# A change to a kernel

A Trainium2 kernel in raw Bass. Each change is traced through the code before it is run; then its result is given, and at the end why.

## The inputs

From the reference program:

~~~python
kernel_name = 'mk_conv_preact_d2_conv_nchw256_r2_3f93f1'
~~~

The reference program's inputs, by name, type and shape:

~~~text
x: float32 [2, 128, 32, 32]
L0_conv_Wq: float32 [8, 16, 16]
L0_conv_bq: float32 [8, 16]
L0_conv_Wk: float32 [8, 16, 16]
L0_conv_bk: float32 [8, 16]
L0_conv_Wv: float32 [8, 16, 16]
L0_conv_bv: float32 [8, 16]
L0_conv_Wp: float32 [8, 16, 16]
L0_conv_bp: float32 [8, 16]
L1_conv_conv_w: float32 [128, 1, 7, 7]
L1_conv_conv_b: float32 [128]
L1_conv_ln_g: float32 [128]
L1_conv_ln_b: float32 [128]
L1_conv_w1: float32 [128, 512]
L1_conv_b1: float32 [512]
L1_conv_w2: float32 [512, 128]
L1_conv_b2: float32 [128]
~~~

## The kernel

This version passes the check below. Parts that the changes do not touch are left out, as marked.

~~~python
from contextlib import ExitStack
import concourse.bass as bass
from concourse import mybir
F32 = mybir.dt.float32
BF16 = mybir.dt.bfloat16
ACT = mybir.ActivationFunctionType
ALU = mybir.AluOpType
AX = mybir.AxisListType
P = 128
B = 2
HEADS, D = 8, 16
SIDE = 32
N = SIDE * SIDE
T = B * HEADS
NT = N // P
HALF = N // 2
PARTS = 3
STACK = 6 * D
ROWS = STACK + PARTS
Q_ORDER = (0, 1, 2, 0, 1, 0)
K_ORDER = (0, 0, 0, 1, 1, 2)
SCALE = float(D) ** -0.5
VW = 32
PR = 4
KS = 7
PAD = KS // 2
WIDE = SIDE + 2 * PAD
PADDED = WIDE * WIDE
SHIFTS = 4
CG = P // SHIFTS
GROUPS = P // CG
SPAN = 2
TAPS = GROUPS * KS * SPAN
HID = 4 * P
FC = HID // P
PE_ROWS = (4, 4)
DVE_TAPS = (12, 12)
POOL_TAPS = tuple(KS * KS - KS * PE_ROWS[b] - DVE_TAPS[b] for b in range(B))
PIECES = ((0, 0, N), (1, 0, HALF), (1, HALF, N))
TOP = SIDE // 2 + PAD
GN_EPS = 1e-5
LN_EPS = 1e-6
(C_WQ, C_WK, C_WV, C_WP, C_ID, C_CENTRE, C_GROUP, C_MEAN, C_ONES, C_MASK) = range(0, 10 * P, P)
C_TAPS = C_MASK + CG
C_CONV = C_TAPS + TAPS
C_COLS = C_CONV + KS * KS
(V_BQ, V_BK, V_BP, V_CB, V_G, V_B, V_B2, V_B1) = range(C_COLS, C_COLS + 8)
C_END = V_B1 + FC
FINISH = HEADS + 1
OT_AT = 128
LAG = 3
def maxima_plan():
    tiles = [(s, i) for s in range(T) for i in range(NT)]
    first = [tiles.pop(0) for _ in range(2 * NT - LAG)]
    counts = [[1] * NT for _ in range(T)]
    counts[FINISH] = [1] * LAG + [0, 0, 1, 2, 1]
    for t in range(FINISH + 1, FINISH + 5):
        counts[t][NT - 1] = 2
    return first, [[[tiles.pop(0) for _ in range(n) if tiles] for n in head] for head in counts]
def turned(t):
    return LAG + 3 if t == FINISH + 1 else LAG + 2
def build(nc, x, wpack, bvrow, ones3, w1, w2, out):
    parts_dram = nc.dram_tensor("parts_dram", (2, B, PARTS, HEADS, D, N), BF16, kind="Internal").ap()
    pad_dram = nc.dram_tensor("pad_dram", (B, P, PADDED + SHIFTS), F32, kind="Internal").ap()
    first_tiles, plan = maxima_plan()
    with ExitStack() as ctx:
        def sb(name, shape, dt=F32):
            return ctx.enter_context(nc.sbuf_tensor(name, shape, dt))
        def sem(name):
            return ctx.enter_context(nc.semaphore(name))
# ... lines 71 to 75 left out
        part = sb("part", [P, 2, PARTS, N], BF16)
        qs = sb("qs", [P, T * N], BF16)
        ks = sb("ks", [P, T * N], BF16)
        va = sb("va", [P, T * NT * VW])
        pr = sb("pr", [P, PR, N])
        mx = sb("mx", [P, 2, NT])
        mres = sb("mres", [P, 2, NT])
        mlast = sb("mlast", [P, 2, NT])
        mparts = sb("mparts", [P, 2, PARTS * NT], BF16)
        mrows = sb("mrows", [PARTS * NT, 2, P], BF16)
        idb = sb("idb", [P, P], BF16)
        u = sb("u", [P, 2, 2 * P])
        rden = sb("rden", [P, 2, 4, 2])
        ot = sb("ot", [P, NT, T * D])
        oc = sb("oc", [P, B, N])
        x1 = xs
        xpad = sb("xpad", [P, PADDED + SHIFTS])
        xr = sb("xr", [P, GROUPS, PADDED + SHIFTS])
        wt = sb("wt", [P, TAPS, CG])
        gn_tiles = [[sb(f"gn{k}_{n}", [P, m]) for n, m in (("stats", 12), ("chan", 2), ("dev", 1), ("spread", 1), ("vareps", 1), ("rstd", 1), ("mean", 1))]
                    for k in range(2 * B)]
        vareps = sb("vareps", [P, len(PIECES), NT])
        rstd = sb("rstd", [P, len(PIECES), NT])
        zeros = sb("zeros", [P, NT])
        power = sb("power", [P, NT])
        loaded = sb("loaded", [P, 1])
        warm = sb("warm", [P, HALF], BF16)
        b1s = sb("b1s", [P, FC])
        w1s = sb("w1s", [P, HID])
        w1g = sb("w1g", [P, HID])
        w2s = sb("w2s", [P, FC, P])
        ps = ctx.enter_context(nc.psum_tensor("ps", [P, 8, HALF], F32))
        sm = [ps[:, 2 * i:2 * i + 2, :].rearrange("p a n -> p (a n)") for i in range(2)]
        st = [ps[:, 4 + i, :] for i in range(2)]
        pv = ps[:, 6, :]
        mi = ps[:, 7, :]
        mt = mi[0:PARTS * NT, 0:P // 2].bitcast(BF16)
        otp = mi[:, OT_AT:OT_AT + 2 * P].rearrange("p (k q v) -> p q k v", q=4, v=VW)
        spare = qs[:, 0:HEADS * N].bitcast(F32)
        acc = [spare[:, b * N:(b + 1) * N] for b in range(B)]
        acc_pool = spare[:, 2 * N:3 * N]
        product = spare[:, 3 * N:4 * N]
        y = [rest[:, b, :] for b in range(B)]
        whole = part[:, :, :, :].rearrange("p i n c -> p (i n c)").bitcast(F32)
        yc = [whole[:, b * N:(b + 1) * N] for b in range(B)]
        sq = y
        yn = xn
        diag = whole[:, B * N:(B + 1) * N]
        hid = [ks[:, 0:HEADS * N].bitcast(F32).rearrange("p (f n) -> p f n", f=FC), pr]
        fin = [oc[:, b, :] for b in range(B)]
        lower = ps[:, 4:6, :].rearrange("p a n -> p (a n)")
        conv_out = sm[0]
        centred = sm[1]
        mlp_out = lower
        def var_out(k):
            return sm[0][:, 0:NT] if k == 0 else pv[:, NT * k:NT * k + tiles(k)]
        def scale_out(k):
            return sm[1] if k == 0 else mi
        def tiles(k):
            return (PIECES[k][2] - PIECES[k][1]) // P
        ident = w[:, C_ID:C_ID + P]
        centre = w[:, C_CENTRE:C_CENTRE + P]
        group = w[:, C_GROUP:C_GROUP + P]
        ones = w[:, C_ONES:C_ONES + P]
        spreadm = ones
        def vec(c, n=1):
            return w[:, c:c + n]
        def image(tile):
            return tile.rearrange("p (a c) -> p a c", c=SIDE)
        def window(k, tap):
            _, lo, hi = PIECES[k]
            dy, dx = tap // KS, tap % KS
            return xpad[:, 0:PADDED].rearrange("p (a c) -> p a c", c=WIDE)[
                :, lo // SIDE + dy:hi // SIDE + dy, dx:dx + SIDE]
        def weight(tap):
            return w[:, C_CONV + tap:C_CONV + tap + 1]
        made = {}
        def S(name, b=None):
            full = name if b is None else f"{name}_{b}"
            if full not in made:
                made[full] = sem(full)
            return made[full]
        s_ready = sem("s_ready")
        max_done = sem("max_done")
        m_step = sem("m_step")
        mt_ready = sem("mt_ready")
# ... lines 162 to 171 left out
        def later(t, n):
            return not isinstance(t, int) or t >= n
        def gn_stats(v, n, source, arrived):
            stats, chan, _, _, _, _, _ = gn_tiles[n]
            for c in range(2):
                v.wait_ge(*arrived(c))
                nc.vector.bn_stats(stats[:, 6 * c:6 * c + 6],
                                   source[:, c * HALF:(c + 1) * HALF]).then_inc(S("gn_stats"), 1)
            v.wait_ge(S("gn_stats"), 2 * n + 2)
            nc.vector.bn_aggr(chan[:, :], stats[:, :]).then_inc(S("gn_chan"), 1)
        def gn_spread(v, n):
            _, chan, dev, spread, _, _, mean = gn_tiles[n]
            v.wait_ge(S("gn_mean"), n + 1)
            v.wait_ge(S("gn_chan"), n + 1)
            nc.vector.tensor_copy(mean[:, :], mi[:, 2 * n:2 * n + 1]).then_inc(S("gn_mean2"), 1)
            v.wait_ge(S("gn_mean2"), n + 1)
            nc.vector.tensor_tensor(dev[:, :], chan[:, 0:1], mean[:, :], ALU.subtract).then_inc(S("gn_dev"), 1)
            v.wait_ge(S("gn_dev"), n + 1)
            nc.vector.scalar_tensor_tensor(out=spread[:, :], in0=dev[:, :], scalar=dev[:, 0:1], in1=chan[:, 1:2],
                                           op0=ALU.mult, op1=ALU.add).then_inc(S("gn_spread"), 1)
        def gn_vareps(v, n):
            v.wait_ge(S("gn_var"), n + 1)
            nc.vector.tensor_scalar(gn_tiles[n][4][:, :], mi[:, 2 * n + 1:2 * n + 2], GN_EPS, None, ALU.add)\
                .then_inc(S("gn_ve"), 1)
        def gn_apply(v, n, source, dest, done):
            rs, mean = gn_tiles[n][5:7]
            v.wait_ge(S("gn_rstd"), n + 1)
            if len(dest.shape) == 2:
                nc.vector.tensor_scalar(dest, source, mean[:, 0:1], rs[:, 0:1],
                                        ALU.subtract, ALU.mult).then_inc(done, 1)
            else:
                for c in range(2):
                    rows = slice(c * SIDE // 2, (c + 1) * SIDE // 2)
                    nc.vector.tensor_scalar(dest[:, rows, :], image(source)[:, rows, :], mean[:, 0:1], rs[:, 0:1],
                                            ALU.subtract, ALU.mult).then_inc(done, 1)
        def gn_pe_mean(t, n):
            t.wait_ge(S("gn_chan"), n + 1)
            nc.tensor.matmul(mi[:, 2 * n:2 * n + 1], group, gn_tiles[n][1][:, 0:1], start=True, stop=True)\
                .then_inc(S("gn_mean"), 1)
        def gn_pe_var(t, n):
            t.wait_ge(S("gn_spread"), n + 1)
            nc.tensor.matmul(mi[:, 2 * n + 1:2 * n + 2], group, gn_tiles[n][3][:, :], start=True, stop=True)\
                .then_inc(S("gn_var"), 1)
        def gn_pool(g, n):
            ve, rs = gn_tiles[n][4:6]
            g.wait_ge(S("gn_ve"), n + 1)
            nc.gpsimd.tensor_tensor(rs[:, :], ve[:, :], power[:, 0:1], ALU.pow).then_inc(S("gn_rstd"), 1)
        @block.sync
        def _(sp):
            def send_parts(b, n):
                for i in range(2):
                    sp.wait_ge(S(f"part{i}{n}", b), 1)
                    sp.dma_start(parts_dram[i, b, n].rearrange("h d n -> (h d) n"),
                                 part[:, i, n, :]).then_inc(S(f"sent{i}{n}", b), 16)
            def fetch_stack(b, n, lo, hi, done):
                for i, (order, dst) in enumerate(((Q_ORDER, qs), (K_ORDER, ks))):
                    sp.wait_ge(S(f"sent{i}{n}", b), 16)
                    for g in range(STACK // D):
                        if order[g] == n:
                            sp.dma_start(
                                dst[g * D:(g + 1) * D, (b * HEADS + lo) * N:(b * HEADS + hi) * N]
                                .rearrange("d (h n) -> d h n", n=N),
                                parts_dram[i, b, n, lo:hi].rearrange("h d n -> d h n")).then_inc(done, 16)
# ... lines 235 to 249 left out
            def row_max(s, r):
                sp.wait_ge(mt_done, s + 1)
                sp.dma_start(qs[STACK:ROWS, bass.ds(s * N, N)].rearrange("r (i p) -> r i p", p=P),
                             mrows[:, r, :]).then_inc(s_mrow[r], 16)
# ... lines 254 to 285 left out
            for k, (b, lo, hi) in enumerate(PIECES):
                sp.wait_ge(S("fin", k), 1)
                sp.dma_start(out[b][:, lo:hi], fin[b][:, lo:hi]).then_inc(S("out"), 16)
            sp.wait_ge(S("out"), 16 * len(PIECES))
        @block.gpsimd
        def _(g):
            nc.gpsimd.memset(power[:, :], -0.5).then_inc(S("power"), 1)
            nc.gpsimd.memset(zeros[:, :], 0.0).then_inc(S("power"), 1)
            nc.gpsimd.memset(warm[:, :], 0.0).then_inc(S("warm"), 1)
            nc.gpsimd.memset(va[:, :], 0.0).then_inc(S("va0"), 1)
            g.wait_ge(S("va0"), 1)
            nc.gpsimd.memset(va[:, :].rearrange("p (t v) -> p t v", v=VW)[:, :, D:D + 1], 1.0).then_inc(S("va0"), 1)
            g.wait_ge(S("power"), 2)
            g.wait_ge(S("w"), 16)
            nc.gpsimd.tensor_copy(idb[:, :], ident).then_inc(S("idb"), 1)
            gn_pool(g, 0)
            gn_pool(g, 1)
            nc.gpsimd.memset(xpad[:, :], 0.0).then_inc(S("xpad0"), 1)
            nc.gpsimd.tensor_tensor(
                wt[:, :, :], w[:, C_TAPS:C_CONV].rearrange("p (m a) -> p m a", a=1).broadcast_to([P, TAPS, CG]),
                w[:, C_MASK:C_MASK + CG].rearrange("p (a c) -> p a c", a=1).broadcast_to([P, TAPS, CG]),
                ALU.mult).then_inc(S("wt"), 1)
            def split_max(s, r):
                if later(s, 2):
                    g.wait_ge(mt_ready, s - 1)
                g.wait_ge(max_done, NT * s + NT)
                hi, mid, lo = (mparts[:, r, n * NT:(n + 1) * NT] for n in range(PARTS))
                nc.gpsimd.tensor_tensor(hi, zeros[:, :], mx[:, r, :], ALU.subtract).then_inc(m_step, 1)
                g.wait_ge(m_step, 5 * s + 1)
                nc.gpsimd.tensor_tensor(mres[:, r, :], mx[:, r, :], hi, ALU.add).then_inc(m_step, 1)
                g.wait_ge(m_step, 5 * s + 2)
                nc.gpsimd.tensor_tensor(mid, zeros[:, :], mres[:, r, :], ALU.subtract).then_inc(m_step, 1)
                g.wait_ge(m_step, 5 * s + 3)
                nc.gpsimd.tensor_tensor(mlast[:, r, :], mres[:, r, :], mid, ALU.add).then_inc(m_step, 1)
                g.wait_ge(m_step, 5 * s + 4)
                nc.gpsimd.tensor_tensor(lo, zeros[:, :], mlast[:, r, :], ALU.subtract).then_inc(m_step, 1)
            split_max(0, 0)
            split_max(1, 1)
            def conv_taps(lo, hi):
                for k in range(lo, min(hi, POOL_TAPS[0])):
                    tap = KS * PE_ROWS[0] + DVE_TAPS[0] + k
                    if k == 0:
                        g.wait_ge(S("xpad", 0), 2)
                        nc.gpsimd.tensor_scalar(image(acc_pool), window(0, tap), weight(tap), 0.0, ALU.mult, ALU.add)\
                            .then_inc(S("pool_tap", 0), 1)
                    else:
                        g.wait_ge(S("pool_tap", 0), k)
                        nc.gpsimd.tensor_scalar(image(product), window(0, tap), weight(tap), 0.0, ALU.mult, ALU.add)\
                            .then_inc(S("pool_product"), 1)
                        g.wait_ge(S("pool_product"), k)
                        nc.gpsimd.tensor_tensor(acc_pool, acc_pool, product, ALU.add).then_inc(S("pool_tap", 0), 1)
            def add_products(h, lo, hi):
                for k in range(max(lo, 1), min(hi, POOL_TAPS[1])):
                    m = (POOL_TAPS[1] - 1) * h + k - 1
                    g.wait_ge(S("act_product"), POOL_TAPS[1] * h + k + 1)
                    if m:
                        g.wait_ge(S("pool_tap", 1), m)
                    half = acc_pool[:, h * HALF:(h + 1) * HALF]
                    nc.gpsimd.tensor_tensor(half, half, product[:, m % 2 * HALF:(m % 2 + 1) * HALF], ALU.add)\
                        .then_inc(S("pool_tap", 1), 1)
            def ln_pow(k):
                g.wait_ge(S("ln_ve", k), 1)
                nc.gpsimd.tensor_tensor(rstd[:, k, 0:tiles(k)], vareps[:, k, 0:tiles(k)], power[:, 0:tiles(k)],
                                        ALU.pow).then_inc(S("ln_rstd", k), 1)
            with g.Fori(1, (FINISH + 1) // 2 + 1) as pair:
                split_max(2 * pair, 0)
                split_max(2 * pair + 1, 1)
            gn_pool(g, B)
            split_max(FINISH + 3, 0)
            conv_taps(0, 2)
            for s in range(FINISH + 4, T):
                split_max(s, s % 2)
                conv_taps(3 * (s - FINISH - 4) + 2, 3 * (s - FINISH - 4) + 5)
            conv_taps(3 * (T - FINISH - 4) + 2, POOL_TAPS[0])
            ln_pow(0)
            gn_pool(g, B + 1)
            add_products(0, 0, POOL_TAPS[1])
            add_products(1, 0, 4)
            ln_pow(1)
            add_products(1, 4, POOL_TAPS[1])
            ln_pow(2)
        @block.scalar
        def _(a):
            a.wait_ge(S("power"), 2)
            nc.scalar.activation(loaded[:, :], zeros[:, 0:1], ACT.Exp).then_inc(S("loaded"), 1)
            a.wait_ge(S("w"), 16)
            a.wait_ge(S("va0"), 2)
            for b in range(B):
                for i in range(2):
                    a.wait_ge(S(f"proj{i}", b), 1)
                    if b:
                        a.wait_ge(S(f"sent{i}0", b - 1), 16)
                    nc.scalar.activation(part[:, i, 0, :], sm[i], ACT.Identity, bias=vec(V_BQ + i)).then_inc(S(f"part{i}0", b), 1)
                    if b:
                        a.wait_ge(S(f"part{i}2", b - 1), 1)
                        nc.scalar.activation(rest[:, i, :], sm[i], ACT.Identity, bias=vec(V_BQ + i))\
                            .then_inc(S(f"copied{i}"), 1)
                a.wait_ge(S("projv", b), 1)
                for c in range(2):
                    for j in range(4):
                        last = nc.scalar.activation(
                            va[:, :].rearrange("p (t j v) -> p j t v", j=NT, v=VW)
                            [:, 4 * c + j, b * HEADS:(b + 1) * HEADS, 0:D],
                            st[c][:, j * P:(j + 1) * P].rearrange("p (h d) -> p h d", d=D), ACT.Copy)
                last.then_inc(S("va", b), 1)
            def copy_max(s, r):
                a.wait_ge(mt_ready, s + 1)
                if later(s, 2):
                    a.wait_ge(s_mrow[r], (s - r) * 8)
                nc.scalar.activation(mrows[:, r, :], mt, ACT.Copy).then_inc(mt_done, 1)
            def copy_u(t, r):
                a.wait_ge(pv_done, NT * t + NT)
                if later(t, 2):
                    a.wait_ge(ot_ready, t - 1)
                nc.scalar.activation(u[:, r, :], pv[:, 0:2 * P], ACT.Copy).then_inc(u_ready, 1)
            def head(t, r, turn=LAG + 2, also={}):
                for j in range(NT):
                    for c in range(2):
                        a.wait_ge(st_ready, 2 * NT * t + (2 * j + c + 1))
                        if c == 0 and not (isinstance(t, int) and NT * t + j < PR):
                            a.wait_ge(pv_done, NT * t + (j - PR + 1))
                        nc.scalar.activation(pr[:, j % PR, c * HALF:(c + 1) * HALF], st[c], ACT.Exp,
                                             scale=SCALE).then_inc(exp_done, 1)
                    if j == 0 and later(t, 1):
                        copy_u(t - 1, 1 - r)
# ... lines 411 to 414 left out
            def copy_oc():
                a.wait_ge(S("ot_T", 0), 1)
                nc.scalar.activation(oc[:, 0, :], sm[0], ACT.Copy).then_inc(S("oc", 0), 1)
            copy_max(0, 0)
            head(0, 0)
# ... lines 420 to 425 left out
            def ln_square(k):
                b, lo, hi = PIECES[k]
                a.wait_ge(S("centred", k), 1)
                nc.scalar.activation(sq[b][:, lo:hi], centred[:, lo:hi], ACT.Square).then_inc(S("sq", k), 1)
                nc.scalar.activation(yc[b][:, lo:hi], centred[:, lo:hi], ACT.Copy).then_inc(S("yc", k), 1)
            def gelus(k, first=0, end=FC):
                b, lo, hi = PIECES[k]
                for f in range(first, end):
                    a.wait_ge(S("hid"), FC * k + f + 1)
                    a.wait_ge(S("b1"), 1)
                    nc.scalar.activation(hid[b][:, f, lo:hi], sm[f % 2][:, lo:hi], ACT.Gelu,
                                         bias=b1s[:, f:f + 1]).then_inc(S("gelu"), 1)
# ... lines 438 to 454 left out
            a.wait_ge(S("ot_T", 1), 1)
            nc.scalar.activation(oc[:, 1, 0:HALF], lower[:, 0:HALF], ACT.Copy).then_inc(S("oc", 1), 1)
            gelus(0)
            products(0, 0, POOL_TAPS[1])
# ... lines 459 to 466 left out
        def _(v):
            def split_rest(i):
                v.wait_ge(S(f"proj{i}", 0), 1)
                v.wait_ge(S(f"part{i}0", 0), 1)
                nc.vector.scalar_tensor_tensor(out=rest[:, i, :], in0=sm[i], scalar=vec(V_BQ + i),
                                               in1=part[:, i, 0, :], op0=ALU.add, op1=ALU.subtract)\
                    .then_inc(S(f"rest{i}", 0), 1)
            def split_copied(i):
                v.wait_ge(S(f"copied{i}"), 1)
                v.wait_ge(S(f"part{i}0", 1), 1)
                nc.vector.tensor_tensor(rest[:, i, :], rest[:, i, :], part[:, i, 0, :], ALU.subtract)\
                    .then_inc(S(f"rest{i}", 1), 1)
            def split_mid(b, i):
                v.wait_ge(S(f"rest{i}", b), 1)
                if b:
                    v.wait_ge(S(f"sent{i}1", b - 1), 16)
                nc.vector.tensor_copy(part[:, i, 1, :], rest[:, i, :]).then_inc(S(f"part{i}1", b), 1)
            def split_low(b, i):
                v.wait_ge(S(f"part{i}1", b), 1)
                if b:
                    v.wait_ge(S(f"sent{i}2", b - 1), 16)
                nc.vector.tensor_tensor(part[:, i, 2, :], rest[:, i, :], part[:, i, 1, :], ALU.subtract)\
                    .then_inc(S(f"part{i}2", b), 1)
# ... lines 490 to 507 left out
            def maxima(s, r, i):
                v.wait_ge(s_ready, NT * s + (i + 1))
                if i == 0 and later(s, 2):
                    v.wait_ge(m_step, 5 * s - 5)
                nc.vector.tensor_reduce(mx[:, r, i:i + 1], sm[i % 2], AX.X, ALU.max).then_inc(max_done, 1)
            def normalise(t, r):
                v.wait_ge(ot_ready, t + 1)
                nc.vector.reciprocal(rden[:, r, :, :], otp[:, :, :, D]).then_inc(rd_ready, 1)
                v.wait_ge(rd_ready, t + 1)
                nc.vector.tensor_tensor(
                    ot[:, :, bass.ds(t * D, D)].rearrange("p (q k) d -> p q k d", k=2),
                    otp[:, :, :, 0:D],
                    rden[:, r, :, :].rearrange("p q (k a) -> p q k a", a=1).broadcast_to([P, 4, 2, D]), ALU.mult).then_inc(ot_done, 1)
            def head(t, r, also={}):
                for i in range(NT):
# ... lines 523 to 525 left out
                    elif i < LAG:
                        maxima(t + 1, 1 - r, NT - LAG + i)
                    else:
                        maxima(t + 2, r, i - LAG)
                    if i == 3 and later(t, 1):
# ... lines 531 to 533 left out
            def residual():
                v.wait_ge(S("projp", 0), 1)
                nc.vector.scalar_tensor_tensor(out=x1[:, 0, :], in0=sm[1], scalar=vec(V_BP), in1=xs[:, 0, :],
                                               op0=ALU.add, op1=ALU.add).then_inc(S("x1", 0), 1)
            inner = xpad[:, 0:PADDED].rearrange("p (a c) -> p a c", c=WIDE)[:, PAD:PAD + SIDE, PAD:PAD + SIDE]
            def conv_taps(k, lo, hi=None):
                b, first, end = PIECES[k]
                before = DVE_TAPS[b] * (k - b)
                sums = image(acc[b][:, first:end])
                for n in range(lo, DVE_TAPS[b] if hi is None else min(hi, DVE_TAPS[b])):
                    tap = KS * PE_ROWS[b] + n
                    if n == 0:
                        v.wait_ge(S("xpad", b), 2)
                        if b == 0:
                            v.wait_ge(st_ready, 2 * NT * (HEADS + 1))
                        nc.vector.tensor_scalar(sums, window(k, tap), weight(tap), vec(V_CB), ALU.mult, ALU.add)\
                            .then_inc(S("dve_tap", b), 1)
                    else:
                        v.wait_ge(S("dve_tap", b), before + n)
                        nc.vector.scalar_tensor_tensor(out=sums, in0=window(k, tap), scalar=weight(tap), in1=sums,
                                                       op0=ALU.mult, op1=ALU.add).then_inc(S("dve_tap", b), 1)
            def conv_sum(k):
                b, lo, hi = PIECES[k]
                v.wait_ge(S("dve_tap", b), DVE_TAPS[b] * (k - b + 1))
                v.wait_ge(S("pool_tap", b), (POOL_TAPS[b] - b) * (k - b + 1))
                nc.vector.tensor_tensor(acc[b][:, lo:hi], acc[b][:, lo:hi], acc_pool[:, lo:hi], ALU.add)\
                    .then_inc(S("acc", k), 1)
                v.wait_ge(S("acc", k), 1)
                v.wait_ge(S(f"conv{lo // HALF}", b), 1)
                v.wait_ge(S(f"conv{hi // HALF - 1}", b), 1)
                nc.vector.tensor_tensor(y[b][:, lo:hi], conv_out[:, lo:hi], acc[b][:, lo:hi], ALU.add)\
                    .then_inc(S("y", k), 1)
            def ln_root(k):
                v.wait_ge(S("ln_var", k), 1)
                nc.vector.tensor_scalar(vareps[:, k, 0:tiles(k)], var_out(k), LN_EPS, None, ALU.add)\
                    .then_inc(S("ln_ve", k), 1)
            def ln_diag(k):
                v.wait_ge(S("ln_rstd", k), 1)
                if k:
                    v.wait_ge(S("scale", k - 1), 1)
                nc.vector.tensor_tensor(
                    diag[:, 0:tiles(k) * P].rearrange("p (i c) -> p i c", c=P),
                    ident.rearrange("p (a c) -> p a c", a=1).broadcast_to([P, tiles(k), P]),
                    rstd[:, k, 0:tiles(k)].rearrange("p (i a) -> p i a", a=1).broadcast_to([P, tiles(k), P]), ALU.mult)\
                    .then_inc(S("diag", k), 1)
            def ln_apply(k):
                b, lo, hi = PIECES[k]
                v.wait_ge(S("scale", k), 1)
                v.wait_ge(S("yc", k), 1)
                nc.vector.tensor_tensor(yn[:, b, lo:hi], yc[b][:, lo:hi], scale_out(k)[:, 0:hi - lo], ALU.mult)\
                    .then_inc(S("yn", k), 1)
            def output(k):
                b, lo, hi = PIECES[k]
                v.wait_ge(S("mlp", k), 1)
                nc.vector.scalar_tensor_tensor(out=fin[b][:, lo:hi], in0=mlp_out[:, lo:hi], scalar=vec(V_B2),
                                               in1=x1[:, b, lo:hi], op0=ALU.add, op1=ALU.add).then_inc(S("fin", k), 1)
            for s, i in first_tiles:
                maxima(s, s, i)
            head(0, 0, {4: lambda: split_low(1, 0)})
            head(1, 1, {4: lambda: split_low(1, 1)})
            with v.Fori(1, FINISH // 2) as pair:
                head(2 * pair, 0)
                head(2 * pair + 1, 1)
            def apply_mid():
                v.wait_ge(S("xpad0"), 1)
                gn_apply(v, B, x1[:, 0, :], inner, S("xpad", 0))
            also = {FINISH: {LAG + 1: residual},
                    FINISH + 1: {4: lambda: gn_stats(v, B, x1[:, 0, :], lambda c: (S("x1", 0), 1))},
                    FINISH + 2: {0: lambda: gn_spread(v, B), 2: lambda: gn_vareps(v, B), 4: apply_mid}}
            for t in range(FINISH - 1, T - 2):
                head(t, t % 2, also.get(t, {}))
            v.wait_ge(S("w12"), 32)
            nc.vector.tensor_scalar(w1g[:, :], w1s[:, :], vec(V_G), None, ALU.mult).then_inc(S("w1g"), 1)
            conv_taps(0, 0, 3)
            v.wait_ge(S("lnb"), 1)
            nc.vector.tensor_tensor(b1s[:, :], sm[1][:, 0:FC], vec(V_B1, FC), ALU.add).then_inc(S("b1"), 1)
            conv_taps(0, 3, 8)
            normalise(T - 3, 1)
            conv_taps(0, 8)
            conv_sum(0)
            ln_root(0)
            ln_diag(0)
            normalise(T - 2, 0)
            ln_apply(0)
            normalise(T - 1, 1)
            v.wait_ge(S("ot_T", 1), 2)
            nc.vector.tensor_copy(oc[:, 1, HALF:N], lower[:, HALF:N]).then_inc(S("oc_low"), 1)
            for c in range(2):
                v.wait_ge(S("projp", 1), c + 1)
                cols = slice(c * HALF, (c + 1) * HALF)
                nc.vector.scalar_tensor_tensor(out=x1[:, 1, cols], in0=lower[:, cols], scalar=vec(V_BP),
                                               in1=xs[:, 1, cols], op0=ALU.add, op1=ALU.add).then_inc(S("x1", 1), 1)
            gn_stats(v, B + 1, x1[:, 1, :], lambda c: (S("x1", 1), c + 1))
            gn_spread(v, B + 1)
            gn_vareps(v, B + 1)
            for h in range(2):
                v.wait_ge(S(f"pad_sent{h}", 0), 16)
            v.wait_ge(S("pool_tap", 0), POOL_TAPS[0])
            gn_apply(v, B + 1, x1[:, 1, :], inner, S("xpad", 1))
            conv_taps(1, 0)
            output(0)
            conv_sum(1)
            conv_taps(2, 0, 5)
            ln_root(1)
            conv_taps(2, 5, 6)
            ln_diag(1)
            conv_taps(2, 6, 8)
            ln_apply(1)
            conv_taps(2, 8)
            conv_sum(2)
            ln_root(2)
            ln_diag(2)
            ln_apply(2)
            output(1)
            output(2)
        @block.tensor
        def _(t_):
            def project(b, i):
                t_.wait_ge(S("xn", b), 1)
                if b:
                    t_.wait_ge(S(f"part{i}0", b - 1), 1)
                    t_.wait_ge(S(f"rest{i}", b - 1), 1)
                for c in range(2):
                    last = nc.tensor.matmul(sm[i][:, c * HALF:(c + 1) * HALF], vec(C_WQ + i * P, P),
                                            xn[:, b, c * HALF:(c + 1) * HALF], start=True, stop=True)
                last.then_inc(S(f"proj{i}", b), 1)
            def project_v(b):
                t_.wait_ge(S("bv"), 16)
                if b:
                    t_.wait_ge(S("va", b - 1), 1)
                for j in range(NT):
                    o = st[j // 4][:, (j % 4) * P:(j % 4 + 1) * P]
                    nc.tensor.matmul(o, xn[:, b, j * P:(j + 1) * P], vec(C_WV, P), start=True, stop=False)
                    last = nc.tensor.matmul(o, ones[0:1, :], bv[:, :], start=False, stop=True)
                last.then_inc(S("projv", b), 1)
            def keep_busy(n):
                for _ in range(n):
                    nc.tensor.matmul(pv, warm[:, 0:P], warm[:, :], start=True, stop=True)
            t_.wait_ge(S("warm"), 1)
            keep_busy(14)
# ... lines 674 to 685 left out
            def scores(s, i):
                if NT * s + i >= 2:
                    t_.wait_ge(max_done, NT * s + (i - 1))
                if (s, i) == (FINISH + 2, 0):
                    t_.wait_ge(S("oc", 0), 1)
                if (s, i) == (FINISH + 2, 1):
                    t_.wait_ge(S("x1", 0), 1)
                for c in range(2):
                    last = nc.tensor.matmul(sm[i % 2][:, c * HALF:(c + 1) * HALF],
                                            qs[0:STACK, bass.ds(s * N + i * P, P)],
                                            ks[0:STACK, bass.ds(s * N + c * HALF, HALF)], start=True, stop=True)
                last.then_inc(s_ready, 1)
            def turn_max(s, r):
                t_.wait_ge(m_step, 5 * s + 5)
                if later(s, 1):
                    t_.wait_ge(mt_done, s)
                if later(s, 2):
                    t_.wait_ge(ot_done, s - 1)
                nc.tensor.transpose(mt, mparts[:, r, :], idb[:, :]).then_inc(mt_ready, 1)
            def turn_u(t, r):
                t_.wait_ge(u_ready, t + 1)
                t_.wait_ge(mt_done, min(t + 2, T))
                if t == FINISH + 1:
                    t_.wait_ge(S("gn_ve"), B + 1)
                if later(t, 1):
                    t_.wait_ge(ot_done, t)
                for i in range(2):
                    last = nc.tensor.transpose(mi[:, OT_AT + i * P:OT_AT + (i + 1) * P],
                                               u[:, r, i * P:(i + 1) * P], ident)
                last.then_inc(ot_ready, 1)
            def scores_t(t, j):
                for c in range(2):
                    if not (isinstance(t, int) and 2 * NT * t + 2 * j + c < 2):
                        t_.wait_ge(exp_done, 2 * NT * t + (2 * j + c - 1))
                    nc.tensor.matmul(st[c], ks[0:ROWS, bass.ds(t * N + j * P, P)],
                                     qs[0:ROWS, bass.ds(t * N + c * HALF, HALF)],
                                     start=True, stop=True).then_inc(st_ready, 1)
            def times_v(t, r, j):
                if j == 0:
                    if later(t, 1):
                        t_.wait_ge(u_ready, t)
                t_.wait_ge(exp_done, 2 * NT * t + (2 * j + 2))
                for q in range(4):
                    last = nc.tensor.matmul(pv[q * VW:(q + 1) * VW, 0:2 * P], va[:, (t * NT + j) * VW:(t * NT + j + 1) * VW],
                                            pr[:, j % PR, 2 * P * q:2 * P * (q + 1)],
                                            start=(j == 0), stop=(j == NT - 1))
                last.then_inc(pv_done, 1)
# ... lines 733 to 750 left out
            def finish_turn():
                t_.wait_ge(ot_done, HEADS)
                t_.wait_ge(max_done, NT * (FINISH + 2) - 1)
                for i in range(NT):
                    last = nc.tensor.transpose(sm[0][:, i * P:(i + 1) * P], ot[:, i, 0:P], ident)
                last.then_inc(S("ot_T", 0), 1)
            def finish_project():
                t_.wait_ge(S("oc", 0), 1)
                t_.wait_ge(max_done, NT * (FINISH + 2))
                for c in range(2):
                    last = nc.tensor.matmul(sm[1][:, c * HALF:(c + 1) * HALF], vec(C_WP, P),
                                            oc[:, 0, c * HALF:(c + 1) * HALF], start=True, stop=True)
                last.then_inc(S("projp", 0), 1)
            def mid_mean():
                t_.wait_ge(mt_done, FINISH + 3)
                t_.wait_ge(ot_done, FINISH + 1)
                gn_pe_mean(t_, B)
# ... lines 768 to 780 left out
            for t in range(T - 2):
# ... lines 782 to 785 left out
                head(t, t % 2, turned(t), also.get(t, ()))
            def conv(b, half, lo, hi):
                if lo == 0:
                    t_.wait_ge(S(f"rep{half}", b), 16 * SHIFTS)
                for m in range(lo, hi):
                    dy, e = m // SPAN, m % SPAN
                    at = (dy + half * SIDE // 2) * WIDE + e * SHIFTS
                    for g in range(GROUPS):
                        rows = xr[:, g, at:at + SIDE // 2 * WIDE].rearrange("p (a c) -> p a c", c=WIDE)
                        last = nc.tensor.matmul(conv_out[g * CG:(g + 1) * CG, half * HALF:(half + 1) * HALF],
                                                wt[:, g * KS * SPAN + m, :], rows[:, :, 0:SIDE],
                                                start=(m == 0), stop=(m == PE_ROWS[b] * SPAN - 1))
                if hi == PE_ROWS[b] * SPAN:
                    last.then_inc(S(f"conv{half}", b), 1)
            def first_bias():
                t_.wait_ge(S("w12"), 32)
                t_.wait_ge(S("wt"), 1)
                t_.wait_ge(max_done, NT * T)
                for f in range(FC):
                    last = nc.tensor.matmul(sm[1][:, f:f + 1], w1s[:, f * P:(f + 1) * P], vec(V_B), start=True, stop=True)
                last.then_inc(S("lnb"), 1)
            def banks(k):
                _, lo, hi = PIECES[k]
                return [slice(c, c + HALF) for c in range(lo, hi, HALF)]
            def centre_out(k):
                b = PIECES[k][0]
                t_.wait_ge(S("y", k), 1)
                t_.wait_ge(S("b1"), 1)
                for cols in banks(k):
                    last = nc.tensor.matmul(centred[:, cols], centre, y[b][:, cols], start=True, stop=True)
                last.then_inc(S("centred", k), 1)
            def ln_var(k):
                b, lo, _ = PIECES[k]
                t_.wait_ge(S("sq", k), 1)
                if k == 2:
                    t_.wait_ge(S("ln_ve", 1), 1)
                for i in range(tiles(k)):
                    last = nc.tensor.matmul(var_out(k)[:, i:i + 1], sq[b][:, lo + i * P:lo + (i + 1) * P],
                                            vec(C_MEAN), start=True, stop=True)
                last.then_inc(S("ln_var", k), 1)
            def ln_scale(k):
                t_.wait_ge(S("diag", k), 1)
                t_.wait_ge(S("yn", 1) if k == 2 else S("yc", k), 1)
                for c in range(len(banks(k))):
                    last = nc.tensor.matmul(scale_out(k)[:, c * HALF:(c + 1) * HALF], ones,
                                            diag[:, c * HALF:(c + 1) * HALF], start=True, stop=True)
                last.then_inc(S("scale", k), 1)
            def mlp(k, f, c=None):
                b = PIECES[k][0]
                if f == 0:
                    t_.wait_ge(S("yn", k), 1)
                    t_.wait_ge(S("w1g"), 1)
                elif f >= 2:
                    t_.wait_ge(S("gelu"), FC * k + f - 1)
                for n, cols in enumerate(banks(k)):
                    if c is None or c == n:
                        last = nc.tensor.matmul(sm[f % 2][:, cols], w1g[:, f * P:(f + 1) * P],
                                                yn[:, b, cols], start=True, stop=True)
                if c != 0:
                    last.then_inc(S("hid"), 1)
            def mlp_down(k, f):
                b = PIECES[k][0]
                t_.wait_ge(S("gelu"), FC * k + f + 1)
                if f == 0:
                    if k:
                        t_.wait_ge(S("fin", 0), 1)
                    else:
                        t_.wait_ge(S("x1", 1), 2)
                for cols in banks(k):
                    last = nc.tensor.matmul(mlp_out[:, cols], w2s[:, f, :], hid[b][:, f, cols],
                                            start=(f == 0), stop=(f == FC - 1), skip_group_check=True)
                if f == FC - 1:
                    last.then_inc(S("mlp", k), 1)
            units = PE_ROWS[0] * SPAN
            head(T - 2, 0, also=[(0, first_bias)] + [(n * 7 // units + 1, conv, 0, 0, n, n + 1) for n in range(units)])
            head(T - 1, 1, None, also=[(n * 2 // units, conv, 0, 1, n, n + 1) for n in range(units)]
                 + [(3, centre_out, 0), (5, ln_var, 0), (7, ln_scale, 0)])
            times_v(T - 1, 1, NT - 1)
            mlp(0, 0, 0)
            turn_u(T - 1, 1)
            mlp(0, 0, 1)
            t_.wait_ge(ot_done, T)
            for i in range(NT):
                last = nc.tensor.transpose(lower[:, i * P:(i + 1) * P], ot[:, i, P:2 * P], ident)
                if i % (NT // 2) == NT // 2 - 1:
                    last.then_inc(S("ot_T", 1), 1)
            mlp(0, 1, 0)
            for c, done in enumerate((S("oc", 1), S("oc_low"))):
                t_.wait_ge(done, 1)
                nc.tensor.matmul(lower[:, c * HALF:(c + 1) * HALF], vec(C_WP, P), oc[:, 1, c * HALF:(c + 1) * HALF],
                                 start=True, stop=True).then_inc(S("projp", 1), 1)
            mlp(0, 1, 1)
            mlp(0, 2)
            gn_pe_mean(t_, B + 1)
            gn_pe_var(t_, B + 1)
            mlp(0, 3)
            for f in range(FC):
                mlp_down(0, f)
            units = PE_ROWS[1] * SPAN
            conv(1, 0, 0, units)
            conv(1, 1, 0, units // 2)
            centre_out(1)
            conv(1, 1, units // 2, units - 1)
            ln_var(1)
            conv(1, 1, units - 1, units)
            ln_scale(1)
            mlp(1, 0)
            mlp(1, 1)
            centre_out(2)
            mlp(1, 2)
            ln_var(2)
            mlp(1, 3)
            mlp_down(1, 0)
            ln_scale(2)
            for f in range(1, FC):
                mlp_down(1, f)
            mlp(2, 0)
            mlp(2, 1)
            for f in range(2, FC):
                mlp(2, f)
                mlp_down(2, f - 2)
            for f in range(2, FC):
                mlp_down(2, f)
    return nc
def kernel(**inputs):
    import numpy as np
    import concourse.bacc as bacc
    from concourse.bass_utils import run_bass_kernel_spmd
    def get(name):
        return np.ascontiguousarray(inputs[name])
    def heads_on_diagonal(m):
        full = np.zeros((P, P), m.dtype)
        for h in range(HEADS):
            full[h * D:(h + 1) * D, h * D:(h + 1) * D] = m[h].T
        return full
    f32 = np.float32
    eye = np.eye(P, dtype=f32)
    centre = (eye - np.full((P, P), 1.0 / P, f32)).astype(f32)
    in_group = np.kron(np.eye(P // 4, dtype=f32), np.full((4, 4), 0.25, f32))
    mask = np.tile(np.eye(CG, dtype=f32), (SHIFTS, 1))
# ... lines 926 to 931 left out
    columns = [get(n).reshape(P, 1) for n in ("L0_conv_bq", "L0_conv_bk", "L0_conv_bp", "L1_conv_conv_b",
                                              "L1_conv_ln_g", "L1_conv_ln_b", "L1_conv_b2")]
    wpack = np.concatenate(
        [heads_on_diagonal(get(f"L0_conv_W{n}")) for n in "qkvp"]
        + [eye, centre, in_group, np.full((P, P), 1.0 / P, f32), np.ones((P, P), f32), mask,
           taps.reshape(P, TAPS), conv_w.reshape(P, KS * KS)]
        + columns + [get("L1_conv_b1").reshape(FC, P).T], axis=1)
    arrays = {
        "x": get("x").reshape(B, P, N),
        "wpack": np.ascontiguousarray(wpack),
        "bvrow": get("L0_conv_bv").reshape(1, P),
        "ones3": np.ones((PARTS, T * N), mybir.dt.np(BF16)),
        "w1": get("L1_conv_w1"),
        "w2": get("L1_conv_w2"),
    }
    nc = bacc.Bacc("TRN2", target_bir_lowering=False, num_devices=1)
    args = [nc.dram_tensor(n, a.shape, mybir.dt.from_np(a.dtype), kind="ExternalInput").ap()
            for n, a in arrays.items()]
    out = nc.dram_tensor("out", (B, P, N), F32, kind="ExternalOutput").ap()
# ... lines 951 to 954 left out
~~~

## The check

Each version is built for the chip and then run in the instruction-level simulator with its race detector on. The run must end, and the outputs must be finite and agree with the reference within bounds. A version can fail by a data race, a semaphore race, a deadlock, NaN or inf, wrong values, a read of memory that it has not written, or a refusal by the build. The simulator fills memory that was never written with NaN and refuses most reads of bytes that still belong to an earlier tile.

## Change 1, to the kernel above

~~~diff
--- before.py
+++ after.py
@@ -33,8 +33,8 @@
 TAPS = GROUPS * KS * SPAN
 HID = 4 * P
 FC = HID // P
-PE_ROWS = (4, 4)
-DVE_TAPS = (12, 12)
+PE_ROWS = (3, 4)
+DVE_TAPS = (15, 12)
 POOL_TAPS = tuple(KS * KS - KS * PE_ROWS[b] - DVE_TAPS[b] for b in range(B))
 PIECES = ((0, 0, N), (1, 0, HALF), (1, HALF, N))
 TOP = SIDE // 2 + PAD
@@ -94,10 +94,10 @@
         wt = sb("wt", [P, TAPS, CG])
         gn_tiles = [[sb(f"gn{k}_{n}", [P, m]) for n, m in (("stats", 12), ("chan", 2), ("dev", 1), ("spread", 1), ("vareps", 1), ("rstd", 1), ("mean", 1))]
                     for k in range(2 * B)]
-        vareps = sb("vareps", [P, len(PIECES), NT])
-        rstd = sb("rstd", [P, len(PIECES), NT])
+        vareps = sb("vareps", [P, len(PIECES), N // 4])
+        rstd = sb("rstd", [P, len(PIECES), N // 4])
         zeros = sb("zeros", [P, NT])
-        power = sb("power", [P, NT])
+        power = sb("power", [P, N // 4])
         loaded = sb("loaded", [P, 1])
         warm = sb("warm", [P, HALF], BF16)
         b1s = sb("b1s", [P, FC])
@@ -120,7 +120,6 @@
         yc = [whole[:, b * N:(b + 1) * N] for b in range(B)]
         sq = y
         yn = xn
-        diag = whole[:, B * N:(B + 1) * N]
         hid = [ks[:, 0:HEADS * N].bitcast(F32).rearrange("p (f n) -> p f n", f=FC), pr]
         fin = [oc[:, b, :] for b in range(B)]
         lower = ps[:, 4:6, :].rearrange("p a n -> p (a n)")
@@ -128,11 +127,11 @@
         centred = sm[1]
         mlp_out = lower
         def var_out(k):
-            return sm[0][:, 0:NT] if k == 0 else pv[:, NT * k:NT * k + tiles(k)]
+            return sm[0][:, 0:quarter(k)] if k == 0 else pv[:, P * k:P * k + quarter(k)]
         def scale_out(k):
             return sm[1] if k == 0 else mi
-        def tiles(k):
-            return (PIECES[k][2] - PIECES[k][1]) // P
+        def quarter(k):
+            return (PIECES[k][2] - PIECES[k][1]) // 4
         ident = w[:, C_ID:C_ID + P]
         centre = w[:, C_CENTRE:C_CENTRE + P]
         group = w[:, C_GROUP:C_GROUP + P]
@@ -345,7 +344,7 @@
                         .then_inc(S("pool_tap", 1), 1)
             def ln_pow(k):
                 g.wait_ge(S("ln_ve", k), 1)
-                nc.gpsimd.tensor_tensor(rstd[:, k, 0:tiles(k)], vareps[:, k, 0:tiles(k)], power[:, 0:tiles(k)],
+                nc.gpsimd.tensor_tensor(rstd[:, k, 0:quarter(k)], vareps[:, k, 0:quarter(k)], power[:, 0:quarter(k)],
                                         ALU.pow).then_inc(S("ln_rstd", k), 1)
             with g.Fori(1, (FINISH + 1) // 2 + 1) as pair:
                 split_max(2 * pair, 0)
@@ -565,17 +564,8 @@
                     .then_inc(S("y", k), 1)
             def ln_root(k):
                 v.wait_ge(S("ln_var", k), 1)
-                nc.vector.tensor_scalar(vareps[:, k, 0:tiles(k)], var_out(k), LN_EPS, None, ALU.add)\
+                nc.vector.tensor_scalar(vareps[:, k, 0:quarter(k)], var_out(k), LN_EPS, None, ALU.add)\
                     .then_inc(S("ln_ve", k), 1)
-            def ln_diag(k):
-                v.wait_ge(S("ln_rstd", k), 1)
-                if k:
-                    v.wait_ge(S("scale", k - 1), 1)
-                nc.vector.tensor_tensor(
-                    diag[:, 0:tiles(k) * P].rearrange("p (i c) -> p i c", c=P),
-                    ident.rearrange("p (a c) -> p a c", a=1).broadcast_to([P, tiles(k), P]),
-                    rstd[:, k, 0:tiles(k)].rearrange("p (i a) -> p i a", a=1).broadcast_to([P, tiles(k), P]), ALU.mult)\
-                    .then_inc(S("diag", k), 1)
             def ln_apply(k):
                 b, lo, hi = PIECES[k]
                 v.wait_ge(S("scale", k), 1)
@@ -607,12 +597,11 @@
             conv_taps(0, 0, 3)
             v.wait_ge(S("lnb"), 1)
             nc.vector.tensor_tensor(b1s[:, :], sm[1][:, 0:FC], vec(V_B1, FC), ALU.add).then_inc(S("b1"), 1)
-            conv_taps(0, 3, 8)
+            conv_taps(0, 3, 5)
             normalise(T - 3, 1)
-            conv_taps(0, 8)
+            conv_taps(0, 5)
             conv_sum(0)
             ln_root(0)
-            ln_diag(0)
             normalise(T - 2, 0)
             ln_apply(0)
             normalise(T - 1, 1)
@@ -632,17 +621,15 @@
             gn_apply(v, B + 1, x1[:, 1, :], inner, S("xpad", 1))
             conv_taps(1, 0)
             output(0)
+            conv_taps(2, 0, 3)
             conv_sum(1)
-            conv_taps(2, 0, 5)
+            conv_taps(2, 3, 8)
             ln_root(1)
-            conv_taps(2, 5, 6)
-            ln_diag(1)
-            conv_taps(2, 6, 8)
+            conv_taps(2, 8, 11)
             ln_apply(1)
-            conv_taps(2, 8)
+            conv_taps(2, 11)
             conv_sum(2)
             ln_root(2)
-            ln_diag(2)
             ln_apply(2)
             output(1)
             output(2)
@@ -819,16 +806,18 @@
                 t_.wait_ge(S("sq", k), 1)
                 if k == 2:
                     t_.wait_ge(S("ln_ve", 1), 1)
-                for i in range(tiles(k)):
-                    last = nc.tensor.matmul(var_out(k)[:, i:i + 1], sq[b][:, lo + i * P:lo + (i + 1) * P],
-                                            vec(C_MEAN), start=True, stop=True)
+                for q in range(4):
+                    last = nc.tensor.matmul(var_out(k)[q * VW:(q + 1) * VW, :], w[:, C_MEAN:C_MEAN + VW],
+                                            sq[b][:, lo + q * quarter(k):lo + (q + 1) * quarter(k)],
+                                            start=True, stop=True)
                 last.then_inc(S("ln_var", k), 1)
             def ln_scale(k):
-                t_.wait_ge(S("diag", k), 1)
+                t_.wait_ge(S("ln_rstd", k), 1)
                 t_.wait_ge(S("yn", 1) if k == 2 else S("yc", k), 1)
-                for c in range(len(banks(k))):
-                    last = nc.tensor.matmul(scale_out(k)[:, c * HALF:(c + 1) * HALF], ones,
-                                            diag[:, c * HALF:(c + 1) * HALF], start=True, stop=True)
+                for q in range(4):
+                    last = nc.tensor.matmul(scale_out(k)[:, q * quarter(k):(q + 1) * quarter(k)],
+                                            ones[q * VW:q * VW + 1, :], rstd[q * VW:q * VW + 1, k, 0:quarter(k)],
+                                            start=True, stop=True)
                 last.then_inc(S("scale", k), 1)
             def mlp(k, f, c=None):
                 b = PIECES[k][0]
@@ -883,11 +872,11 @@
                 mlp_down(0, f)
             units = PE_ROWS[1] * SPAN
             conv(1, 0, 0, units)
-            conv(1, 1, 0, units // 2)
+            conv(1, 1, 0, 2)
             centre_out(1)
-            conv(1, 1, units // 2, units - 1)
+            conv(1, 1, 2, units - 2)
             ln_var(1)
-            conv(1, 1, units - 1, units)
+            conv(1, 1, units - 2, units)
             ln_scale(1)
             mlp(1, 0)
             mlp(1, 1)
~~~

### Trace

1. The diff, hunk by hunk.
- Constants: `PE_ROWS = (3, 4)`, `DVE_TAPS = (15, 12)`, so `POOL_TAPS` goes from (9, 9) to (49−21−15, 9) = (13, 9).
- `vareps` and `rstd` become [128, 3, 256]; `power` becomes [128, 256].
- `diag` is removed.
- `var_out(0)` is `sm[0][:, 0:256]` (bank 0); `var_out(1)` and `var_out(2)` are `pv[:, 128:256]` and `pv[:, 256:384]` (bank 6). `quarter(k)` gives 256, 128, 128.
- `ln_pow` and `ln_root` use `quarter(k)` columns.
- `ln_diag` is removed, with its waits on `ln_rstd_k` and `scale_{k-1}` and its increment of `diag_k`.
- The VectorE `conv_taps` ranges are cut anew; `conv_taps(2, 0, 3)` moves ahead of `conv_sum(1)`.
- `ln_var`: four matmuls, each into 32 partitions.
- `ln_scale`: waits on `ln_rstd_k`; four matmuls with one-partition operands at partitions 0, 32, 64, 96.
- The TensorE `conv(1, 1, ...)` cuts become 0-2, 2-6, 6-8.

2. Tap coverage, batch 0. TensorE: `units = 3 * SPAN = 6`, `dy = m // 2` runs 0..2, taps 0..20, `stop` at m = 5. VectorE: `tap = 21 + n`, n = 0..14 through ranges (0,3), (3,5), (5,15), taps 21..35; `conv_sum(0)` waits `dve_tap_0 >= 15 * 1`, and 15 increments arrive. GpSimd: `tap = 21 + 15 + k`, taps 36..48. With FINISH = 9 and T = 16 the calls are (0,2), then s = 13, 14, 15 give (2,5), (5,8), (8,11), then `conv_taps(3 * 3 + 2, 13)` gives (11,13). All 13 run and `pool_tap_0` reaches 13, the value `(POOL_TAPS[0] - 0) * 1` awaited. The 49 taps are each counted once. The `taps` packing (kernel) and the row copies (replicate) are partly left out.

3. The `also` positions: `n * 7 // 6 + 1` for n = 0..5 gives 1, 2, 3, 4, 5, 6; `n * 2 // 6` gives 0, 0, 0, 1, 1, 1. All lie within 0..7 and ascend, so m = 0 with `start=True` comes first. The body of `head` is left out.

4. Batch 1, VectorE. Piece 1 takes `dve_tap_1` to 12. Piece 2 has `before = 12`; ranges (0,3), (3,8), (8,11), (11,12) cover n = 0..11, with waits 13..23, ending at 24. Does `conv_taps(2, 0, 3)` before `conv_sum(1)` clash? It writes `acc[1][:, 512:1024]`, while `conv_sum(1)` touches columns 0:512 and waits `>= 12`, whose increments come from one in-order queue. The bytes are disjoint. `ln_apply(1)` reads `mi` behind `scale_1`, unchanged.

5. TensorE cuts for `conv(1, 1)`: m = 0..1, 2..5, 6..7, all into bank 1 with `start` only at m = 0. Between them `centre_out(1)` writes bank 2 and `ln_var(1)` bank 6, so no `start=True` clears bits of bank 1. `ln_scale(1)` follows m = 7. Is there a cycle? `centre_out(1)` needs `y_1`, from `conv_sum(1)`, which needs `conv0_1` from `conv(1, 0, 0, 8)`, issued earlier. `ln_root(1)` needs `ln_var_1`, issued before the increment of `conv1_1` that `conv_sum(2)` needs later. GpSimd's `ln_pow(1)` needs `ln_ve_1`, and `conv_sum(2)` needs `pool_tap_1 >= 16` after it; `ln_root(1)` precedes `conv_sum(2)` on VectorE, so the chain resolves.

6. `ln_var` arithmetic. `lhsT = w[:, C_MEAN:C_MEAN + 32]` is [128, 32] of 1/128; `rhs` is [128, quarter]. Output partitions 32q..32q+31, column j, hold the mean square of token `lo + q * quarter + j`. All 128 partitions are written, so `ln_root` and `ln_pow` read only written bytes; `power` is set over `power[:, :]` to −0.5 before `g.wait_ge(S("power"), 2)`. These four writes are different column tiles of one bank, which the Trainium skill page "PSUM — Partial Sum Buffer" allows at the same time, since the partitions are disjoint.

7. Wider `var_out`. For k = 0 columns 0:256 of bank 0 held `conv_out`; `ln_var(0)` waits `sq_0`, which follows `centred_0`, `y_0` and so the read in `conv_sum(0)`. For k = 2 the wait `S("ln_ve", 1)` keeps the write to bank 6 off the read of `ln_root(1)`. For k = 1 the last reader of `pv[:, 0:256]` is `copy_u(15)`; `turn_u(T - 1, 1)` waits `u_ready >= 16` earlier on TensorE. That wait covers columns 128:256.

8. The removed waits. `scale_{k-1}` guarded `diag`, which no longer exists, and each k has its own `rstd[:, k]`. `ln_rstd_k` moves to TensorE, directly before the read of `rstd`. The readers of the destination: for k = 0, `centred` is read by both activations in `ln_square(0)`, covered by `yc_0` here and `sq_0` in `ln_var(0)`. For k = 2, `yn_1` covers the read of `mi` by `ln_apply(1)`. For k = 1, `mi` was last read by `gn_vareps(B + 1)`, which precedes `xpad_1`, `y_1` and `yc_1` by semaphores. Each hazard has its wait.

9. `ln_scale` arithmetic. `ones[32q:32q+1, :]` is [1, 128] and `rstd[32q:32q+1, k, 0:quarter]` is [1, quarter]; both start at partition 32q, so the row position matches. The output, 128 partitions by `quarter` columns at `q * quarter`, carries the rstd of the matching tokens. Values are right if the writes land.

10. Where do those four writes land, and from which tiles? The contraction is one partition, starting at 0, 32, 64, 96. By the Trainium skill page "TensorE: Matmul & The Clock Gate", the row of the tile position comes from the operands' start partition, and matmuls in distinct row groups run concurrently, starting a few ns apart. So these are four row tiles.
- k = 0: `sm[1]` is banks 2-3. q = 0 writes columns 0:256 and q = 1 columns 256:512, both bank 2; q = 2 and q = 3 both write bank 3.
- k = 1, 2: `mi` is bank 7; q = 0..3 write 0:128, 128:256, 256:384, 384:512 of that one bank.
Every output spans all 128 partitions, hence all four quadrants.

11. Does anything separate them? The loop `for q in range(4)` holds no wait, and only `last.then_inc(S("scale", k), 1)` increments. In-order start and end of matmuls does not prevent overlap in time. The Trainium skill page on PSUM states that different row tiles cannot access one bank at once, that software must synchronise them, and that disjoint columns do not help; two such writes raised the collision error. The old `ln_scale` used full 128-row operands, one bank each. The pair q = 0, q = 1 of `ln_scale(0)` is an unguarded bank conflict.

12. Space. Growth per partition: `vareps` and `rstd` 2 × (3072 − 96) = 5952 bytes, `power` 1024 − 32 = 992, total 6944. The printed tiles of the old version sum to about 184 KiB (`qs`, `ks` 32 each, `xr` 22.6, `va`, `pr` 16 each, `part` 12, others); `w`, `xs`, `xn`, `rest`, `bv` are declared in lines left out, so the total cannot be closed. It lies near the limit, which leaves a refusal possible.

13. Weighing. Tap counts, semaphore values and read coverage hold. The row-tile conflict of step 11 stands in the instruction stream on every schedule and is first met at `ln_scale(0)` in bank 2. A build refusal for space, or for the row tiles themselves, would come earlier but is not shown by the printed lines. The forecast is a PSUM bank conflict reported as a race.

Verdict before the run: it fails with a data race (chance of passing: 30 in 100).

### Result

The version failed with a data race.

~~~text
PsumBankConflict: PSUM bank conflict (core 0): PE WRITE(ps) and the earlier PE WRITE(ps) both use PSUM bank 2, partitions 0-31, and nothing orders them: the earlier instruction is PE instruction #1203 and engine PE is only synchronized with PE instructions through #1192. PSUM collision: two Tensor Engine matmuls from different row tiles (stationary operands at SBUF partitions 0 and 32, tiling mode 32x128) write the same PSUM bank quadrant (partitions 0-127 and 0-127) without ordering. The PE array runs different row tiles of one tiling mode concurrently; on trn2 this is NRT error 1004 (PSUM_COLLISION) at 4 or more fp32 columns per matmul and silently wrong sums at 1-2 columns.
Prior Instruction I-3745 :  PE Matmult wait:S[yc_0]>=1 out=[dt.float32@ps_set+1024:[[4096, 128], [1, 256]]] in=[dt.float32@rstd_set:[[768, 1], [1, 256]], dt.float32@w_set+1024:[[1300, 1], [1, 128]]] start_tensor_calc=True stop_tensor_calc=True tile_size=(32, 128) tile_position=(0, 0) 
Current Instruction I-3746 :  PE Matmult out=[dt.float32@ps_set+1280:[[4096, 128], [1, 256]]] in=[dt.float32@rstd_set+24576:[[768, 1], [1, 256]], dt.float32@w_set+42624:[[1300, 1], [1, 128]]] start_tensor_calc=True stop_tensor_calc=True tile_size=(32, 128) tile_position=(32, 0) 
~~~

## Trying a fix

Steps 10 and 11 found this fault: I-3745 and I-3746 are q = 0 and q = 1 of `ln_scale(0)`, at tile positions (0, 0) and (32, 0), both in bank 2. Each later matmul must wait for its predecessor's completion; `ln_apply` must await all four increments.

~~~diff
--- before.py
+++ after.py
@@ -569,5 +569,5 @@
             def ln_apply(k):
                 b, lo, hi = PIECES[k]
-                v.wait_ge(S("scale", k), 1)
+                v.wait_ge(S("scale", k), 4)
                 v.wait_ge(S("yc", k), 1)
                 nc.vector.tensor_tensor(yn[:, b, lo:hi], yc[b][:, lo:hi], scale_out(k)[:, 0:hi - lo], ALU.mult)\
@@ -816,8 +816,9 @@
                 t_.wait_ge(S("yn", 1) if k == 2 else S("yc", k), 1)
                 for q in range(4):
-                    last = nc.tensor.matmul(scale_out(k)[:, q * quarter(k):(q + 1) * quarter(k)],
-                                            ones[q * VW:q * VW + 1, :], rstd[q * VW:q * VW + 1, k, 0:quarter(k)],
-                                            start=True, stop=True)
-                last.then_inc(S("scale", k), 1)
+                    if q:
+                        t_.wait_ge(S("scale", k), q)
+                    nc.tensor.matmul(scale_out(k)[:, q * quarter(k):(q + 1) * quarter(k)],
+                                     ones[q * VW:q * VW + 1, :], rstd[q * VW:q * VW + 1, k, 0:quarter(k)],
+                                     start=True, stop=True).then_inc(S("scale", k), 1)
             def mlp(k, f, c=None):
                 b = PIECES[k][0]
~~~

Each matmul after q = 0 now starts only after its predecessor has completed, in banks 2, 3 and 7 alike. `ln_scale(2)` stays behind `yn_1`, which now follows all four increments of `scale_1`. The counts 1, 2, 3 on TensorE and 4 on VectorE match the increments, and no other printed line waits on `scale`. The build already finished, so space is no concern. A later race or wrong value hidden by the conflict is the remaining risk, and a modest one. Chance of passing: 86 in 100.

The patched version passed the check.

The pass confirms that the bank conflict was the only fault the check met; the patched version was not run on a chip. The patch cures it by real completion waits, and gives up the overlap of the row tiles. "Each later matmul must wait for its predecessor's completion" is too strong: in `ln_scale(0)`, q = 2 writes bank 3 and q = 1 bank 2, so that one wait is more order than the fault needs.

## Why change 1 failed

The deciding rule is the one of step 11. The old `ln_scale` was safe because `ones` and `diag` spanned all 128 partitions, a single row tile.

A chip would meet the fault too: the message gives error 1004 for 4 or more fp32 columns per matmul, and these have 256 or 128 (not run here).

The trace in hindsight. The forecast was right, by the right cause; steps 10 and 11 decided it. One figure is false: in step 12 the printed tiles of the old version sum to about 170 KiB per partition, not 184. Step 12 also rested on left-out declarations; the version was built and simulated, so neither space nor the row tiles brought a refusal. Steps 2 and 3 leaned on left-out lines of `kernel`, `replicate` and `head`; the patched version keeps those tap counts and cuts and passes, which settles them for the simulator. The further conflicts in banks 3 and 7 were not reached in the failing run; the patched version orders those writes too.

To carry over. When a change slices matmul operands so that they start at partitions 32, 64 or 96, work out the PSUM bank of each output: two matmuls from different row tiles of one tiling mode, consecutive or not, that write one bank and quadrant need a wait or an explicit drain that orders them, or separate banks, even with disjoint columns.
